# A change to a kernel

A Trainium2 kernel in raw Bass. Each change is traced through the code before it is run; then its result is given, and at the end why.

## The inputs

The reference program's inputs, by name, type and shape:

~~~text
x: float32 [16, 128, 256]
ctx_2048: float32 [16, 128, 256]
g_xattn: float32 [2]
g_ffn: float32 [2]
L0_xattn_Wq: float32 [256, 256]
L0_xattn_bq: float32 [256]
L0_xattn_Wkv: float32 [256, 512]
L0_xattn_bkv: float32 [512]
L0_xattn_Wp: float32 [256, 256]
L0_xattn_bp: float32 [256]
L0_ffn_w_norm: float32 [256]
L0_ffn_w_router: float32 [256, 32]
L0_ffn_w_gate: float32 [32, 256, 176]
L0_ffn_w_up: float32 [32, 256, 176]
L0_ffn_w_down: float32 [32, 176, 256]
L0_ffn_sw_gate: float32 [256, 704]
L0_ffn_sw_up: float32 [256, 704]
L0_ffn_sw_down: float32 [704, 256]
L0_ffn_w_shared_gate: float32 [256, 1]
L1_xattn_time_decay: float32 [256]
L1_xattn_time_first: float32 [256]
L1_ffn_gate_w: float32 [256, 8]
L1_ffn_w_gate: float32 [8, 256, 176]
L1_ffn_w_up: float32 [8, 256, 176]
L1_ffn_w_down: float32 [8, 176, 256]
L1_ffn_sw_gate: float32 [256, 352]
L1_ffn_sw_up: float32 [256, 352]
L1_ffn_sw_down: float32 [352, 256]
~~~

## The kernel

This version passes the check below. Parts that the changes do not touch are left out, as marked.

~~~python
from contextlib import ExitStack, contextmanager
import numpy as np
import concourse.bass as bass
from concourse import mybir
ALU = mybir.AluOpType
ACT = mybir.ActivationFunctionType
AX = mybir.AxisListType
F32 = mybir.dt.float32
BF16 = mybir.dt.bfloat16
F16 = mybir.dt.float16
U8 = mybir.dt.uint8
U16 = mybir.dt.uint16
U32 = mybir.dt.uint32
ds = bass.ds
P = 128
# ... lines 16 to 19 left out
class Mark:
    def __init__(self, name, rel, loop):
        self.name, self.rel, self.loop = name, rel, loop
# ... lines 23 to 25 left out
class Ledger:
    HEAD_START = 1024
    def __init__(self, nc, ctx):
        self.nc = nc
        self.engines = {"pe": nc.tensor, "dve": nc.vector, "act": nc.scalar, "pool": nc.gpsimd, "sp": nc.sync}
        self.sem = {n: ctx.enter_context(nc.semaphore(f"finished_{n}")) for n in ("pe", "dve", "act", "pool")}
        self.count = {n: self.HEAD_START for n in self.sem}
        self.loop = None
        self.loops = 0
        self.seen = {}
        for n in self.sem:
            self.engines[n].sem_inc(self.sem[n], self.HEAD_START)
    def done(self, name, instruction):
        self.count[name] += 1
        instruction.then_inc(self.sem[name], 1)
        return Mark(name, self.count[name], self.loop)
    def wait(self, waiter, marks, back=0):
        best = {}
        for m in marks:
            if m is None:
                continue
            key = (m.name, m.loop.number if m.loop else 0)
            if key not in best or best[key].rel < m.rel:
                best[key] = m
        for m in best.values():
            lp = m.loop
            if lp is None:
                known, value = m.rel, m.rel
            elif lp.open:
                known, value = None, lp.i * lp.per[m.name] + (lp.start[m.name] + m.rel - back * lp.per[m.name])
            else:
                known = value = lp.start[m.name] + (lp.n - 1) * lp.per[m.name] + m.rel
            key = (waiter, m.name)
            if known is not None:
                if self.seen.get(key, 0) >= known:
                    continue
                self.seen[key] = known
            else:
                key = (waiter, m.name, lp.number)
                if self.seen.get(key, -10**9) >= m.rel - back * lp.per[m.name]:
                    continue
                self.seen[key] = m.rel - back * lp.per[m.name]
            self.engines[waiter].wait_ge(self.sem[m.name], value)
    def run(self, name, after, build):
        self.wait(name, after)
        return self.done(name, build(self.engines[name]))
    @contextmanager
    def repeat(self, n, **per):
        per = {e: per.get(e, 0) for e in self.sem}
        start = dict(self.count)
        with self.nc.Fori(0, n) as i:
            self.loops += 1
            self.loop = Loop(self.loops, i, n, per, start)
            self.count = {e: 0 for e in self.sem}
            yield i
            assert self.count == per, f"counts in one iteration: {self.count}"
        self.loop.open = False
        self.loop = None
        self.count = {e: start[e] + n * per[e] for e in self.sem}
    def meet(self):
        marks = [Mark(n, self.count[n], None) for n in self.sem]
        for waiter in self.engines:
            self.wait(waiter, marks)
def program(nc, a, out, stop=None):
    x, ctx_in = a["x"], a["ctx_2048"]
    B, T, C = x.shape
    NT = B
    NTOK = NT * T
    H = 16
    HD = C // H
    CK = C // P
    NPAIR = H // 2
    KB = 64
    E0, K0, F0 = a["L0_ffn_w_gate"].shape[0], 4, a["L0_ffn_w_gate"].shape[2]
    CAP = 128
    FS0 = a["L0_ffn_sw_gate"].shape[1]
    E1, K1, F1 = a["L1_ffn_w_gate"].shape[0], 2, a["L1_ffn_w_gate"].shape[2]
    FS1 = a["L1_ffn_sw_gate"].shape[1]
    FC = F0 // 2
# ... lines 105 to 116 stand in the diff
            return whole.enter_context(nc.semaphore(name))
        def dve(after, build):
            return led.run("dve", after, build)
        def act(after, build):
            return led.run("act", after, build)
        def pool(after, build):
            return led.run("pool", after, build)
        def buffers(stack):
            return lambda name, shape, dt=F32: stack.enter_context(nc.sbuf_tensor(name, shape, dt))
        sb = buffers(whole)
        bank = whole.enter_context(nc.psum_tensor("bank", [P, 8, 512], F32))
        def flat(b0, b1):
            return bank[:, b0:b1, :].rearrange("p b n -> p (b n)")
        def matmuls(after, groups):
            led.wait("pe", after)
            for dst, terms in groups:
                for n, (lhsT, rhs) in enumerate(terms):
                    mm = nc.tensor.matmul(dst, lhsT, rhs, start=(n == 0), stop=(n == len(terms) - 1))
            return led.done("pe", mm)
        def transposes(after, pairs, ident):
            led.wait("pe", after)
            for dst, src in pairs:
                mm = nc.tensor.transpose(dst, src, ident)
            return led.done("pe", mm)
        def previous_iteration(waiter, *names):
            for n in names:
                led.wait(waiter, [Mark(n, led.loop.per[n], led.loop)], back=1)
        x_sb = sb("x_sb", [P, NT, C])
        ctxT = sb("ctxT", [P, CK, NTOK])
        ident = sb("ident", [P, P])
        ident_b = sb("ident_b", [P, P], BF16)
        ones_row = sb("ones_row", [1, P])
        eps_ln = sb("eps_ln", [P, 1])
        eps_rms = sb("eps_rms", [P, 1])
        gates = sb("gates", [P, 4])
        tgates = sb("tgates", [P, 4])
# ... lines 153 to 155 left out
        rstd = sb("rstd", [P, NT])
        nmr = sb("nmr", [P, NT])
        s_x = [sem(f"x_loaded_{g}") for g in range(NG)]
        s_ctx = [sem(f"ctx_loaded_{g}") for g in range(NG)]
        s_wa, s_wp, s_g = sem("attention_weights_loaded"), sem("projection_weights_loaded"), sem("gates_loaded")
        s_zero = sem("dispatched_rows_zeroed")
# ... lines 162 to 164 left out
        with ExitStack() as attention:
# ... lines 166 to 173 left out
            with ExitStack() as prepare:
                sp_ = buffers(prepare)
# ... lines 176 to 182 left out
                y1, y2 = sp_("y1", [P, G, C]), sp_("y2", [P, G, C])
                qint = sp_("qint", [P, G, C], BF16)
                qrep = sp_("qrep", [P, G, H, KB], BF16)
# ... lines 186 to 192 stand in the diff
                fetch_tokens(0)
                nc.sync.dma_start(wq[:], a["L0_xattn_Wq"].rearrange("(c p) n -> p c n", p=P)).then_inc(s_wa, 16)
                nc.sync.dma_start(bq_row[:], a["L0_xattn_bq"].rearrange("(a n) -> a n", a=1)).then_inc(s_wa, 16)
# ... lines 196 to 206 left out
                m_id = pool([m], lambda e: e.affine_select(out=ident[:], in_=ident[:], compare_op=ALU.not_equal, fill=1.0,
                                                           base=0, pattern=[[-1, P]], channel_multiplier=1))
                m_idb = pool([m_id], lambda e: e.tensor_copy(ident_b[:], ident[:]))
                pool([], lambda e: e.memset(ones_row[:], 1.0))
                m_pad = [pool([], lambda e: e.memset(qrep[:, :, :, 3 * HD:KB], 0.0)),
# ... lines 212 to 220 stand in the diff
                    return dve(ready, lambda e: e.bn_stats(stats[:, t, :], x_sb[:, t, :]))
                def layer_stats(m, t0=0, t1=NT):
                    led.wait("dve", [m])
# ... lines 224 to 236 left out
                led.wait("pe", [m_idb])
                led.wait("act", m_pad)
                led.wait("pool", m_pad)
                led.wait("dve", m_pad)
# ... lines 241 to 248 left out
                def inputs(g):
                    led.wait("dve", [M.get(("turn x", g - 1)), first_stats(0, G) if g == 0 else m_stats])
# ... lines 251 to 287 left out
                def quantise_q(g):
# ... lines 289 to 292 left out
                    led.wait("act", [m, M.get(("q back", g - 1, 3))])
# ... lines 294 to 314 left out
                def put_k(g, k, m, view):
                    first = g * G * P + (k // 2) * 2 * P + k % 2
# ... lines 317 to 347 left out
                for c in range(CK):
# ... lines 349 to 351 left out
                    for b in range(2):
                        view = bank[:, 2 * c + b, :].bitcast(BF16)
                        mt = transposes([mc], [(view[:, k * P:(k + 1) * P], vint[:, c, (8 * b + k) * P:(8 * b + k + 1) * P]) for k in range(8)], ident_b[:])
# ... lines 355 to 365 left out
            NBLK = NHEAD * NBLOCK
# ... lines 367 to 373 left out
            LEAD, BEHIND = 6 * NBLOCK, 5
# ... lines 375 to 449 left out
            def attention_vector(ve):
                for r in range(max(max(tile_end), NRED) + 1):
                    if r < NRED:
                        first = 3 * (r // 2) + 2 * (r % 2)
                        count = min(2 if r % 2 == 0 else 1, NBLK - first)
# ... lines 455 to 461 left out
                    if r in tile_end:
                        t = tile_end[r]
                        ve.wait_ge(s_rn, t + 1)
                        ve.reciprocal(rnorm[:, t % 2, :], rnorm[:, t % 2, :]).then_inc(s_rnv, 1)
                        ve.wait_ge(s_rnv, t + 1)
                        ve.wait_ge(s_val, H * (t + 1))
                        ve.tensor_tensor(attn[:, t, :].rearrange("p (h d) -> p h d", h=H),
                                         bank[:, 7, 0:C].rearrange("p (h d) -> p h d", h=H),
                                         rnorm[:, t % 2, :].unsqueeze(2).broadcast_to([P, H, HD]), ALU.mult).then_inc(s_ofree, 1)
            def attention_scalar(ac):
                for n in range(NHEAD):
                    t, h = divmod(n, H)
                    ac.wait_ge(s_bias, group_index[n] + 1)
                    if n >= 3:
                        ac.wait_ge(s_turn[n % 3], 16 * (n // 3))
                    if h == 0 and t >= 2:
                        ac.wait_ge(s_rn, t - 1)
                    for u in range(2):
                        ac.wait_ge(s_unit, 2 * n + u + 1)
                        ac.activation(weight8[:, n % 3, u * 1024:(u + 1) * 1024], unit[u], ACT.Exp, bias=bias[:, n:n + 1],
                                      scale=sq_all[:, n:n + 1], accum_out=norm[:, t % 2, h, u:u + 1]).then_inc(s_exp, 1)
            def pad_queries(sp, t):
                for parity in range(2):
                    rows = slice(KB * parity, KB * parity + KB)
                    sp.dma_start(query2[rows, t % 2, parity:H:2, :], qT_all[rows, :, t * P:(t + 1) * P]).then_inc(s_q2[t % 2], 16)
            def attention_sync(sp):
                sp.wait_ge(s_qz, 1)
                pad_queries(sp, 0)
                for n in range(NHEAD):
                    t, h = divmod(n, H)
                    if h == 1 and t + 1 < NT:
                        if t > 0:
                            sp.wait_ge(s_max, last_reduction(NBLOCK * H * t - 1) + 1)
                            sp.wait_ge(s_exp, 2 * H * t)
                        pad_queries(sp, t + 1)
                    sp.wait_ge(s_exp, 2 * n + 2)
                    if n >= 3:
                        sp.wait_ge(s_wide, n - 2)
                    sp.dma_start_transpose(turned8[:, n % 3, :, :], weight8[:, n % 3, :].bitcast(U16)).then_inc(s_turn[n % 3], 16)
            def make_biases(po, i):
                n0, k = group_of[i]
                sh = shift[:, n0:n0 + k]
                po.wait_ge(s_shift, i + 1)
                po.tensor_tensor(sh, sh, nsq_all[:, n0:n0 + k], ALU.mult).then_inc(s_scaled, 1)
                po.wait_ge(s_scaled, i + 1)
                po.tensor_scalar(bias[:, n0:n0 + k], sh, LN255, None, ALU.add).then_inc(s_bias, 1)
            def attention_pool(po):
                po.memset(query2[:], 0.0).then_inc(s_qz, 1)
                for i in range(3):
                    make_biases(po, i)
                for n in range(NHEAD):
                    if n % 4 == 3 and n // 4 + 3 < len(group_of):
                        make_biases(po, n // 4 + 3)
                    po.wait_ge(s_turn[n % 3], 16 * (n // 3 + 1))
                    if n >= 3:
                        po.wait_ge(s_val, n - 2)
# ... lines 518 to 520 left out
                    if h == H - 1:
                        if t >= 2:
                            po.wait_ge(s_ofree, t - 1)
                        po.wait_ge(s_exp, 2 * (n + 1))
                        po.tensor_tensor(rnorm[:, t % 2, :], norm[:, t % 2, :, 0], norm[:, t % 2, :, 1], ALU.add).then_inc(s_rn, 1)
# ... lines 526 to 542 left out
            for g in range(NG):
# ... lines 544 to 552 left out
                for k in range(G):
                    last_stats = tile_stats(g * G + k, [added[g]])
            led.meet()
        def turn_and_route(make, rows, destT, w=None, n=0, logits=None):
            made = {g: make(g) for g in range(2)}
            read, copied = {}, {}
# ... lines 559 to 573 left out
        def load(s, dst, src):
            nc.sync.dma_start(dst, src).then_inc(s, 16)
# ... lines 576 to 583 left out
                mh = dve([ms, mu, free["hidden"]], lambda e: e.tensor_tensor(hT[0:w, c, :], sil[0:w, b, :], bank[0:w, 2 + b, :], ALU.mult))
# ... lines 585 to 588 left out
        def top_experts(sr, logits, E, K, tag, ready):
            pr = sr(tag + "pr", [P, NT, E])
            top8, idx8 = sr(tag + "top8", [P, NT, 8]), sr(tag + "idx8", [P, NT, 8], U32)
# ... lines 592 to 602 left out
            led.wait("dve", [m])
            for t in range(NT):
                m = dve([], lambda e: e.max(top8[:, t, :], pr[:, t, :]))
            led.wait("dve", [m])
            for t in range(NT):
                m = dve([], lambda e: e.max_index(idx8[:, t, :], top8[:, t, :], pr[:, t, :]))
            m = dve([m], lambda e: e.tensor_copy(idxf[:].rearrange("p (t k) -> p t k", k=K), idx8[:, :, 0:K]))
# ... lines 610 to 616 stand in the diff
            first, slot = s(tag + "first", [P, E]), s(tag + "slot", [P, NT, E])
            picked, destf = s(tag + "picked", [P, NT * K, E]), s(tag + "destf", [P, NT * K])
            mc = pool([], lambda e: e.memset(every[:], 1.0))
            mc = pool([mc], lambda e: e.affine_select(out=before[:], in_=every[:], compare_op=ALU.is_gt, fill=0.0, base=0,
                                                      pattern=[[1, P]], channel_multiplier=-1))
            top8, hot, m = top_experts(s, logits, E, K, tag, ready)
# ... lines 623 to 638 left out
            place = bank[:, 7, 0:NT * E].rearrange("p (t e) -> p t e", e=E)
# ... lines 640 to 646 left out
            else:
                nblocks = owner.shape[1]
# ... lines 649 to 662 left out
                mp = dve([mp], lambda e: e.tensor_scalar(own[:], own[:], float(E - 1), None, ALU.min))
                dve([mp], lambda e: e.tensor_copy(owner, own[:]))
                m = dve([m, mf], lambda e: e.tensor_tensor(slot[:], place, first[:].unsqueeze(1).broadcast_to([P, NT, E]), ALU.add))
# ... lines 666 to 682 stand in the diff
                                                 in_=rows[:, t, :], in_offset=None, bounds_check=target.shape[0] - 1,
                                                 oob_is_err=False).then_inc(s_done, 16)
        def shared_block(i, xT, gate_w, up_w, down_w, widths, hT, sil, acc, gate, before_acc, between):
# ... lines 686 to 690 left out
            led.wait("dve", before_acc)
            for k in range(G):
                src = flat(4, 6)[:, k * C:(k + 1) * C]
                if gate is None:
                    m2 = dve([m], lambda e: e.tensor_copy(acc[:, i * G + k, :], src))
                else:
# ... lines 697 to 795 stand in the diff
                    for t in range(first, first + G):
                        last = tile_stats(t, [last])
                return last
            m = shared(2, between=lambda: add(0))
# ... lines 800 to 806 stand in the diff
        NW0 = len(WID0)
        with ExitStack() as ffn:
# ... lines 809 to 827 stand in the diff
                sqr = sr("sqr", [P, 2, C])
                load(s_wn, wn[:], a["L0_ffn_w_norm"].partition_broadcast(P))
                load(s_wn, wrt[:, :, 0:E0], a["L0_ffn_w_router"].rearrange("(c p) n -> p c n", p=P))
# ... lines 831 to 834 left out
                     pool([], lambda e: e.memset(swd[:, NW0 - 1, :], 0.0))]
                led.wait("sp", m)
                load(s_wf, swg[:, :, 0:FS0], a["L0_ffn_sw_gate"].rearrange("(c p) n -> p c n", p=P))
# ... lines 838 to 843 stand in the diff
                    m = dve([], lambda e: e.tensor_scalar(acc[:, t, :], x_sb[:, t, :], rstd[:, t:t + 1], nmr[:, t:t + 1], ALU.mult, ALU.add))
                    m2 = act([m] + ([m2] if t >= 2 else []), lambda e: e.activation(sqr[:, t % 2, :], acc[:, t, :], ACT.Square, accum_out=ss[:, t:t + 1]))
                m = act([m2], lambda e: e.activation(ss[:], ss[:], ACT.Sqrt, bias=eps_rms[:], scale=1.0 / C))
                m_r = dve([m], lambda e: e.reciprocal(rinv[:], ss[:]))
                nc.vector.wait_ge(s_wn, 48)
                nc.tensor.wait_ge(s_wn, 48)
# ... lines 850 to 860 stand in the diff
                m_sg = dve([m], lambda e: e.reciprocal(sgate[:], sgate[:]))
                nc.gpsimd.wait_ge(s_zero, 16 * ZEROED)
                dispatch(s_scatter, put, K0, rows0, dispatched, m_d)
                nc.tensor.wait_ge(s_wf, 64)
                with led.repeat(2, pe=13, act=6, dve=10) as i:
                    previous_iteration("pe", "act", "dve")
                    previous_iteration("act", "dve")
                    previous_iteration("dve", "pe")
                    shared0(i, [m_sg])
                led.meet()
# ... lines 871 to 894 stand in the diff
        with ExitStack() as mixing:
            sm = buffers(mixing)
            kc = sm("kc", [P, CK, NTOK])
# ... lines 898 to 926 left out
            m_d, m_skv = {}, {}
# ... lines 928 to 934 left out
            m_n = {}
# ... lines 936 to 942 left out
            for g in range(NG):
# ... lines 944 to 950 left out
                for k in range(G):
                    last_stats = tile_stats(g * G + k, [added["mixed", g]])
            led.meet()
        s_w1, s_v1 = sem("ffn1_weights_loaded"), sem("ffn1_router_loaded")
        s_scatter1 = sem("rows_dispatched_1")
        s_out = sem("output_stored")
        WID1 = [P] * (FS1 // P) + ([FS1 % P] if FS1 % P else [])
        with ExitStack() as ffn1:
# ... lines 959 to 965 stand in the diff
            v1g, v1u = s1("v1g", [P, CK, FS1]), s1("v1u", [P, CK, FS1])
            v1d = s1("v1d", [P, len(WID1), C])
            hT1, sil1 = s1("hT1", [P, len(WID1), 512]), s1("sil1", [P, 2, 512])
            def shared1(i, before_acc=(), between=None):
                return shared_block(i, xT1, lambda c, k: v1g[:, k, c * P:c * P + WID1[c]], lambda c, k: v1u[:, k, c * P:c * P + WID1[c]],
# ... lines 971 to 977 stand in the diff
                load(s_v1, v1u[:], a["L1_ffn_sw_up"].rearrange("(c p) n -> p c n", p=P))
                for c, w in enumerate(WID1):
                    load(s_v1, v1d[0:w, c, :], a["L1_ffn_sw_down"][c * P:c * P + w, :])
                for e in range(E1):
                    load(s_w1, w1gu[:, e, :, 0:F1], a["L1_ffn_w_gate"][e].rearrange("(c p) n -> p c n", p=P))
                    load(s_w1, w1gu[:, e, :, F1:], a["L1_ffn_w_up"][e].rearrange("(c p) n -> p c n", p=P))
                    load(s_w1, w1d[:, e, :, :], a["L1_ffn_w_down"][e].rearrange("(c p) n -> p c n", p=FC))
                nc.tensor.wait_ge(s_v1, 16 * (3 + len(WID1)))
# ... lines 986 to 992 stand in the diff
                    previous_iteration("act", "dve")
                    previous_iteration("dve", "pe")
                    shared1(i)
                led.meet()
                for e in ("sp", "pool"):
# ... lines 998 to 1016 stand in the diff
    import numpy as _np
    import concourse.bacc as _bacc
    from concourse.bass_utils import run_bass_kernel_spmd as _run
# ... lines 1020 to 1028 left out
~~~

## The check

Each version is built for the chip and then run in the instruction-level simulator with its race detector on. The run must end, and the outputs must be finite and agree with the reference within bounds. A version can fail by a data race, a semaphore race, a deadlock, NaN or inf, wrong values, a read of memory that it has not written, or a refusal by the build. The simulator fills memory that was never written with NaN and refuses most reads of bytes that still belong to an earlier tile.

## Change 1, to the kernel above

~~~diff
--- before.py
+++ after.py
@@ -105,12 +105,15 @@
     G = 4
     NG = NT // G
     assert T == P and F0 == F1 and CK == 2 and NTOK == 2048
-    dispatched = nc.dram_tensor("dispatched_rows", [E0 * CAP, C], F32).ap()
-    answered = nc.dram_tensor("answered_rows", [E0 * CAP, C], F32).ap()
+    W_AT, D_AT, ID_AT = C, C + 4, C + 8
+    RW = C + 9
+    NSUM = NTOK + 512
+    dispatched = nc.dram_tensor("dispatched_rows", [E0 * CAP, RW], F32).ap()
+    sums = [nc.dram_tensor(f"expert_sums_{k}", [NSUM, C], F32).ap() for k in range(2)]
     NBLOCKS1 = -(-(NTOK * K1 // P + E1) // 8) * 8
-    dispatched1 = nc.dram_tensor("dispatched_rows_1", [NBLOCKS1 * P, C], F32).ap()
-    answered1 = nc.dram_tensor("answered_rows_1", [NBLOCKS1 * P, C], F32).ap()
-    ZEROED = (E0 * CAP + NBLOCKS1 * P) // 512
+    dispatched1 = nc.dram_tensor("dispatched_rows_1", [NBLOCKS1 * P, RW], F32).ap()
+    sums1 = [nc.dram_tensor(f"expert_sums_1_{k}", [NSUM, C], F32).ap() for k in range(2)]
+    ZEROED = (E0 * CAP + NBLOCKS1 * P + 4 * NSUM) // 512
     with ExitStack() as whole:
         led = Ledger(nc, whole)
         def sem(name):
@@ -186,7 +189,7 @@
                 ksplit = sp_("ksplit", [P, G, H, KB], BF16)
                 small = sp_("small", [P, 3, G * H])
                 vmax = sp_("vmax", [P, CK, NG])
-                zeros = sp_("zeros", [P, 1024])
+                zeros = sp_("zeros", [P, 4, RW])
                 def fetch_tokens(g):
                     nc.sync.dma_start(x_sb[:, g * G:(g + 1) * G, :], xr[:, g * G:(g + 1) * G, :]).then_inc(s_x[g], 16)
                     nc.scalar.dma_start(ctx_sb[:, g * G:(g + 1) * G, :], cr[:, g * G:(g + 1) * G, :]).then_inc(s_ctx[g], 16)
@@ -212,9 +215,13 @@
                          pool([], lambda e: e.memset(ksplit[:, :, :, 3 * HD:KB], 0.0))]
                 m_z = pool([], lambda e: e.memset(zeros[:], 0.0))
                 led.wait("sp", [m_z])
+                for rows in [t[512 * r:512 * (r + 1), :] for t in sums + sums1 for r in range(NSUM // 512)]:
+                    nc.sync.dma_start(rows.rearrange("(p f) c -> p f c", p=P), zeros[:, :, 0:C]).then_inc(s_zero, 16)
+                m_z = pool([m_z], lambda e: e.iota(zeros[:, :, ID_AT].bitcast(U32), pattern=[[1, 4]], base=NTOK, channel_multiplier=4))
+                led.wait("sp", [m_z])
                 for rows in [dispatched[512 * r:512 * (r + 1), :] for r in range(E0 * CAP // 512)] + \
                             [dispatched1[512 * r:512 * (r + 1), :] for r in range(NBLOCKS1 * P // 512)]:
-                    nc.sync.dma_start(rows.rearrange("(p f) c -> p (f c)", p=P), zeros[:]).then_inc(s_zero, 16)
+                    nc.sync.dma_start(rows.rearrange("(p f) c -> p f c", p=P), zeros[:]).then_inc(s_zero, 16)
                 m_eps = dve([], lambda e: e.memset(eps_ln[:], LN_EPS))
                 dve([], lambda e: e.memset(eps_rms[:], RMS_EPS))
                 def tile_stats(t, ready):
@@ -610,7 +617,7 @@
             m = dve([m, mi], lambda e: e.tensor_tensor(hot[:], iota_f[:].unsqueeze(1).broadcast_to([P, NT * K, E]),
                                                        idxf[:].unsqueeze(2).broadcast_to([P, NT * K, E]), ALU.is_equal))
             return top8, hot, m
-        def route(tag, stack, logits, E, K, ready, capacity, dest, wts, owner=None, put=None):
+        def route(tag, stack, logits, E, K, ready, capacity, put, rows, owner=None):
             s = buffers(stack)
             before, every = s(tag + "before", [P, P], BF16), s(tag + "every", [P, P], BF16)
             mask, prefix = s(tag + "mask", [P, NT, E], BF16), s(tag + "prefix", [P, 2, NT, E], BF16)
@@ -666,17 +673,14 @@
             m = dve([m], lambda e: e.tensor_tensor(picked[:].rearrange("p (t k) e -> p t k e", k=K), hot4,
                                                    slot[:].unsqueeze(2).broadcast_to([P, NT, K, E]), ALU.mult))
             m = dve([m], lambda e: e.tensor_reduce(destf[:], picked[:], AX.X, ALU.add))
-            m_r = m
-            m_d = dve([m], lambda e: e.tensor_copy((dest if put is None else put)[:].rearrange("p t k -> p (t k)"), destf[:]))
-            if capacity is not None:
-                dve([m_r], lambda e: e.tensor_scalar(dest[:].rearrange("p t k -> p (t k)"), destf[:], float(E * capacity - 1), None, ALU.min))
-                m = dve([m], lambda e: e.scalar_tensor_tensor(wts[:], destf[:].rearrange("p (t k) -> p t k", k=K), float(E * capacity),
-                                                              top8[:, :, 0:K], ALU.is_lt, ALU.mult))
-            else:
-                m = dve([], lambda e: e.tensor_copy(wts[:], top8[:, :, 0:K]))
-            return m_d
+            m_v = pool([], lambda e: e.memset(rows[:, :, W_AT:ID_AT], 0.0))
+            m_n = pool([], lambda e: e.iota(rows[:, :, ID_AT].bitcast(U32), pattern=[[P, NT]], base=0, channel_multiplier=1))
+            m_t = dve([m, m_v], lambda e: e.tensor_copy(rows[:, :, D_AT:D_AT + K], destf[:].rearrange("p (t k) -> p t k", k=K)))
+            m_w = dve([], lambda e: e.tensor_copy(rows[:, :, W_AT:W_AT + K], top8[:, :, 0:K]))
+            m_d = dve([m], lambda e: e.tensor_copy(put[:].rearrange("p t k -> p (t k)"), destf[:]))
+            return [m_n, m_t, m_w, m_d]
         def dispatch(s_done, dest, K, rows, target, m_d):
-            led.wait("pool", [m_d])
+            led.wait("pool", m_d)
             for t in range(NT):
                 for k in range(K):
                     nc.gpsimd.indirect_dma_start(out=target, out_offset=bass.IndirectOffsetOnAxis(ap=dest[:, t, k:k + 1], axis=0),
@@ -697,99 +701,151 @@
                     m2 = dve([m], lambda e: e.scalar_tensor_tensor(acc[:, i * G + k, :], src, gate[:, ds(i * G + k, 1)],
                                                                    acc[:, i * G + k, :], ALU.mult, ALU.add))
             return m2
-        def expert_blocks(tag, stack, nblocks, source, target, load_weights, weights):
+        def expert_stage(tag, stack, nblocks, K, source, sums, weights, load_weights=None):
             s_ = buffers(stack)
-            SLOTS, STORES, TURN, F2 = 8, 4, 8, 2 * F0
-            erow, erowT = s_(tag + "erow", [P, SLOTS, C]), s_(tag + "erowT", [P, 2, CK, P])
-            esil, eh, ehT = s_(tag + "esil", [P, 2, F0]), s_(tag + "eh", [P, 2, F0]), s_(tag + "ehT", [FC, 2, 2, P])
+            SLOTS, STORES, F2 = 8, 4, 2 * F0
+            erow, erowT = s_(tag + "erow", [P, SLOTS, RW]), s_(tag + "erowT", [P, 2, CK * P])
+            esil, eh, ehT = s_(tag + "esil", [P, 2, F0]), s_(tag + "eh", [P, 2, F0]), s_(tag + "ehT", [FC, 2, 2 * P])
             yrow = s_(tag + "yrow", [P, STORES, C])
-            s_ew = [sem(f"{tag}expert_loaded_{s}") for s in range(SLOTS)]
-            s_ey = [sem(f"{tag}answer_stored_{s}") for s in range(STORES)]
-            for s in range(STORES):
-                nc.scalar.nop().then_inc(s_ey[s], 16)
-            order = []
-            for s in range(TURN + 2):
-                order += [("rows", s + 1)] if s + 1 < TURN else []
-                order += [("hidden", s)] if s < TURN else []
-                order += [("turn", s - 1)] if 0 <= s - 1 < TURN else []
-                order += [("answer", s - 2)] if 0 <= s - 2 < TURN else []
-            order = [("rows", 0)] + order
-            makes = {"rows": (("pe", "rows read"), ("act", "rowsT")), "hidden": (("pe", "hidden"), ("act", "silu"), ("dve", "h")),
-                     "turn": (("pe", "turn"), ("dve", "hT")), "answer": (("pe", "answer"), ("act", "y"))}
-            count, place = {"pe": 0, "act": 0, "dve": 0}, {}
-            for what, s in order:
-                for engine, step in makes[what]:
-                    count[engine] += 1
-                    place[step, s] = (engine, count[engine])
-            with led.repeat(nblocks // TURN, **count) as i:
-                m = {}
-                def need(waiter, *steps):
-                    for step, s in steps:
-                        if s >= 0:
-                            led.wait(waiter, [m[step, s]])
-                        else:
-                            engine, rel = place[step, s + TURN]
-                            led.wait(waiter, [Mark(engine, rel, led.loop)], back=1)
-                def fetch(s):
-                    need("sp", ("answer", s - SLOTS))
-                    load(s_ew[s % SLOTS], erow[:, s % SLOTS, :], source[ds((i * TURN + s) * P, P), :])
-                    return 16 * (1 + load_weights(s % SLOTS, i * TURN + s, s_ew[s % SLOTS]))
-                def rows(s):
-                    n = fetched.pop(s)
-                    nc.tensor.wait_ge(s_ew[s % SLOTS], n)
-                    nc.tensor.nop().then_inc(s_ew[s % SLOTS], -n)
-                    need("pe", ("rowsT", s - 2))
-                    mt = transposes([], [(bank[:, s % 2, c * P:(c + 1) * P], erow[:, s % SLOTS, c * P:(c + 1) * P]) for c in range(CK)], ident[:])
-                    need("act", ("hidden", s - 2))
-                    m["rowsT", s] = act([mt], lambda e: e.copy(erowT[:, s % 2, :, :].rearrange("p c n -> p (c n)"), bank[:, s % 2, 0:CK * P]))
-                def hidden(s):
-                    gate_up, _ = weights(s % SLOTS, i * TURN + s)
-                    need("pe", ("rowsT", s), ("h", s - 2))
-                    m["hidden", s] = matmuls([], [(bank[:, 2 + s % 2, 0:F2], [(erowT[:, s % 2, k, :], gate_up(k)) for k in range(CK)])])
-                    need("act", ("hidden", s), ("h", s - 2))
-                    m["silu", s] = act([], lambda e: e.activation(esil[:, s % 2, :], bank[:, 2 + s % 2, 0:F0], ACT.Silu))
-                    need("dve", ("silu", s), ("turn", s - 2))
-                    m["h", s] = dve([], lambda e: e.tensor_tensor(eh[:, s % 2, :], esil[:, s % 2, :], bank[:, 2 + s % 2, F0:F2], ALU.mult))
-                def turn(s):
-                    need("pe", ("h", s), ("hT", s - 2))
-                    m["turn", s] = transposes([], [(bank[0:FC, 4 + s % 2, c * P:(c + 1) * P], eh[:, s % 2, c * FC:(c + 1) * FC]) for c in range(2)], ident[:])
-                    need("dve", ("turn", s), ("answer", s - 2))
-                    m["hT", s] = dve([], lambda e: e.tensor_copy(ehT[:, s % 2, :, :].rearrange("p c n -> p (c n)"), bank[0:FC, 4 + s % 2, 0:2 * P]))
-                def answer(s):
-                    _, down = weights(s % SLOTS, i * TURN + s)
-                    need("pe", ("hT", s), ("y", s - 2))
-                    m["answer", s] = matmuls([], [(bank[:, 6 + s % 2, 0:C], [(ehT[:, s % 2, c, :], down(c)) for c in range(2)])])
-                    nc.scalar.wait_ge(s_ey[s % STORES], 16)
-                    nc.scalar.nop().then_inc(s_ey[s % STORES], -16)
-                    m["y", s] = act([m["answer", s]], lambda e: e.copy(yrow[:, s % STORES, :], bank[:, 6 + s % 2, 0:C]))
-                    led.wait("act", [m["y", s]])
-                    nc.scalar.dma_start(target[ds((i * TURN + s) * P, P), :], yrow[:, s % STORES, :]).then_inc(s_ey[s % STORES], 16)
-                fetched = {s: fetch(s) for s in range(SLOTS)}
-                for what, s in order:
-                    {"rows": rows, "hidden": hidden, "turn": turn, "answer": answer}[what](s)
-            for s in range(STORES):
-                nc.scalar.wait_ge(s_ey[s], 16)
-            act([], lambda e: e.copy(mark[:], eps_ln[:]))
-        def combine(tag, stack, K, source, dest, wts, acc, tgate, shared, store=None):
+            slot_i, slot_no = s_(tag + "slot_i", [P, nblocks], U32), s_(tag + "slot_no", [P, nblocks])
+            chosen, share = s_(tag + "chosen", [P, 2, K]), s_(tag + "share", [P, nblocks])
+            s_row = [sem(f"{tag}rows_fetched_{k}") for k in range(SLOTS)]
+            s_turned, s_rowsT = sem(tag + "rows_turned"), sem(tag + "turned_rows_copied")
+            s_hid, s_sil, s_h = sem(tag + "gate_up_ready"), sem(tag + "silu_ready"), sem(tag + "hidden_ready")
+            s_hturn, s_hT = sem(tag + "hidden_turned"), sem(tag + "turned_hidden_copied")
+            s_ans, s_y, s_share = sem(tag + "answers_ready"), sem(tag + "answers_weighted"), sem(tag + "shares_ready")
+            s_add = [sem(f"{tag}answers_added_{k}") for k in range(2)]
+            s_slots = sem(tag + "slot_numbers_ready")
+            def added_by(block):
+                return s_add[block % 2], 16 * (block // 2 + 1)
+            def expert_sync(sp):
+                for b in range(nblocks):
+                    k = b % SLOTS
+                    if b >= SLOTS:
+                        sp.wait_ge(s_turned, b - SLOTS + 1)
+                        sp.wait_ge(s_share, b - SLOTS + 1)
+                        sp.wait_ge(*added_by(b - SLOTS))
+                    sp.dma_start(erow[:, k, :], source[b * P:(b + 1) * P, :]).then_inc(s_row[k], 16)
+                    if load_weights:
+                        if b >= SLOTS:
+                            sp.wait_ge(s_ans, b - SLOTS + 1)
+                        load_weights(sp, b)
+            def expert_tensor(pe):
+                def turn_rows(b):
+                    pe.wait_ge(s_row[b % SLOTS], 16 * (b // SLOTS + 1))
+                    if b >= 2:
+                        pe.wait_ge(s_rowsT, b - 1)
+                    for c in range(CK):
+                        mm = pe.transpose(bank[:, b % 2, c * P:(c + 1) * P], erow[:, b % SLOTS, c * P:(c + 1) * P], ident[:])
+                    mm.then_inc(s_turned, 1)
+                def hidden(b):
+                    gate_up, _ = weights(b)
+                    pe.wait_ge(s_rowsT, b + 1)
+                    if b >= 2:
+                        pe.wait_ge(s_h, b - 1)
+                    for c in range(CK):
+                        mm = pe.matmul(bank[:, 2 + b % 2, 0:F2], erowT[:, b % 2, c * P:(c + 1) * P], gate_up(c), start=(c == 0), stop=(c == CK - 1))
+                    mm.then_inc(s_hid, 1)
+                def turn_hidden(b):
+                    pe.wait_ge(s_h, b + 1)
+                    if b >= 2:
+                        pe.wait_ge(s_hT, b - 1)
+                    for c in range(2):
+                        mm = pe.transpose(bank[0:FC, 4 + b % 2, c * P:(c + 1) * P], eh[:, b % 2, c * FC:(c + 1) * FC], ident[:])
+                    mm.then_inc(s_hturn, 1)
+                def answer(b):
+                    _, down = weights(b)
+                    pe.wait_ge(s_hT, b + 1)
+                    if b >= 2:
+                        pe.wait_ge(s_y, b - 1)
+                    for c in range(2):
+                        mm = pe.matmul(bank[:, 6 + b % 2, 0:C], ehT[:, b % 2, c * P:(c + 1) * P], down(c), start=(c == 0), stop=(c == 1))
+                    mm.then_inc(s_ans, 1)
+                turn_rows(0)
+                for i in range(nblocks + 2):
+                    if i + 1 < nblocks:
+                        turn_rows(i + 1)
+                    if i < nblocks:
+                        hidden(i)
+                    if 0 <= i - 1 < nblocks:
+                        turn_hidden(i - 1)
+                    if i >= 2:
+                        answer(i - 2)
+            def expert_scalar(ac):
+                def copy_rows(b):
+                    ac.wait_ge(s_turned, b + 1)
+                    if b >= 2:
+                        ac.wait_ge(s_hid, b - 1)
+                    ac.activation(erowT[:, b % 2, :], bank[:, b % 2, 0:CK * P], ACT.Copy).then_inc(s_rowsT, 1)
+                copy_rows(0)
+                for i in range(nblocks + 2):
+                    if i + 1 < nblocks:
+                        copy_rows(i + 1)
+                    if i < nblocks:
+                        ac.wait_ge(s_hid, i + 1)
+                        if i >= 2:
+                            ac.wait_ge(s_h, i - 1)
+                        ac.activation(esil[:, i % 2, :], bank[:, 2 + i % 2, 0:F0], ACT.Silu).then_inc(s_sil, 1)
+                    if i >= 2:
+                        b = i - 2
+                        ac.wait_ge(s_ans, b + 1)
+                        ac.wait_ge(s_share, b + 1)
+                        if b >= STORES:
+                            ac.wait_ge(*added_by(b - STORES))
+                        ac.activation(yrow[:, b % STORES, :], bank[:, 6 + b % 2, 0:C], ACT.Copy, scale=share[:, b:b + 1]).then_inc(s_y, 1)
+            def expert_vector(ve):
+                ve.wait_ge(s_slots, 2)
+                for i in range(nblocks + 1):
+                    if i < nblocks:
+                        r = erow[:, i % SLOTS, :]
+                        ve.wait_ge(s_row[i % SLOTS], 16 * (i // SLOTS + 1))
+                        ve.scalar_tensor_tensor(chosen[:, i % 2, :], r[:, D_AT:D_AT + K], slot_no[:, i:i + 1], r[:, W_AT:W_AT + K],
+                                                ALU.is_equal, ALU.mult, accum_out=share[:, i:i + 1]).then_inc(s_share, 1)
+                    if i >= 1:
+                        b = i - 1
+                        ve.wait_ge(s_hturn, b + 1)
+                        if b >= 2:
+                            ve.wait_ge(s_ans, b - 1)
+                        ve.tensor_copy(ehT[:, b % 2, :], bank[0:FC, 4 + b % 2, 0:2 * P]).then_inc(s_hT, 1)
+                    if i < nblocks:
+                        ve.wait_ge(s_sil, i + 1)
+                        if i >= 2:
+                            ve.wait_ge(s_hturn, i - 1)
+                        ve.tensor_tensor(eh[:, i % 2, :], esil[:, i % 2, :], bank[:, 2 + i % 2, F0:F2], ALU.mult).then_inc(s_h, 1)
+            def expert_pool(po):
+                po.iota(slot_i[:], pattern=[[P, nblocks]], base=0, channel_multiplier=1).then_inc(s_slots, 1)
+                po.wait_ge(s_slots, 1)
+                po.tensor_copy(slot_no[:], slot_i[:]).then_inc(s_slots, 1)
+                for b in range(nblocks):
+                    po.wait_ge(s_row[b % SLOTS], 16 * (b // SLOTS + 1))
+                    po.wait_ge(s_y, b + 1)
+                    if b >= 2:
+                        po.wait_ge(*added_by(b - 2))
+                    po.indirect_dma_start(out=sums[b % 2], out_offset=bass.IndirectOffsetOnAxis(ap=erow[:, b % SLOTS, ID_AT:ID_AT + 1].bitcast(U32), axis=0),
+                                          in_=yrow[:, b % STORES, :], in_offset=None, compute_op=ALU.add).then_inc(s_add[b % 2], 16)
+            expert_sync(nc.sync)
+            expert_tensor(nc.tensor)
+            expert_scalar(nc.scalar)
+            expert_vector(nc.vector)
+            expert_pool(nc.gpsimd)
+            for e in (nc.sync, nc.tensor, nc.scalar, nc.vector, nc.gpsimd):
+                e.wait_ge(*added_by(nblocks - 2))
+                e.wait_ge(*added_by(nblocks - 1))
+        def combine(tag, stack, sums, acc, tgate, shared, store=None):
             s_ = buffers(stack)
-            got = s_(tag + "got", [P, NT, K, C])
-            s_got = [sem(f"{tag}answers_fetched_{t}") for t in range(NT)]
-            for t in range(NT):
-                for k in range(K):
-                    nc.gpsimd.indirect_dma_start(out=got[:, t, k, :], out_offset=None, in_=source,
-                                                 in_offset=bass.IndirectOffsetOnAxis(ap=dest[:, t, k:k + 1], axis=0),
-                                                 bounds_check=source.shape[0] - 1, oob_is_err=False).then_inc(s_got[t], 16)
+            got = s_(tag + "got", [P, 2, NT, C])
+            s_got = [sem(f"{tag}sums_fetched_{g}") for g in range(NG)]
+            for g in range(NG):
+                for k in range(2):
+                    nc.sync.dma_start(got[:, k, g * G:(g + 1) * G, :], sums[k][g * G * P:(g + 1) * G * P, :].rearrange("(t p) c -> p t c", p=P)).then_inc(s_got[g], 16)
             def add(first, after=()):
-                m = {}
+                group = slice(first, first + G)
                 led.wait("dve", after)
+                nc.vector.wait_ge(s_got[first // G], 32)
+                m = dve([], lambda e: e.tensor_tensor(got[:, 0, group, :], got[:, 0, group, :], got[:, 1, group, :], ALU.add))
+                m = dve([m], lambda e: e.tensor_tensor(acc[:, group, :], acc[:, group, :], got[:, 0, group, :], ALU.add))
                 for t in range(first, first + G):
-                    nc.vector.wait_ge(s_got[t], 16 * K)
-                for k in range(K):
-                    for t in range(first, first + G):
-                        m[t] = dve([m.get(t)], lambda e: e.scalar_tensor_tensor(acc[:, t, :], got[:, t, k, :], wts[:, t, k:k + 1],
-                                                                                acc[:, t, :], ALU.mult, ALU.add))
-                for t in range(first, first + G):
-                    last = dve([m[t]], lambda e: e.scalar_tensor_tensor(x_sb[:, t, :], acc[:, t, :], tgate, x_sb[:, t, :], ALU.mult, ALU.add))
+                    last = dve([m], lambda e: e.scalar_tensor_tensor(x_sb[:, t, :], acc[:, t, :], tgate, x_sb[:, t, :], ALU.mult, ALU.add))
                 if store:
                     store(first, last)
                 else:
@@ -800,7 +856,6 @@
             add(G, [m])
             m = shared(3, between=lambda: add(2 * G))
             return add(3 * G, [m])
-        mark = sb("mark", [P, 1])
         s_wf, s_wn = sem("ffn0_weights_loaded"), sem("ffn0_norm_loaded")
         s_scatter = sem("rows_dispatched")
         WID0 = [P] * -(-FS0 // P)
@@ -809,19 +864,25 @@
             sf = buffers(ffn)
             acc = sf("acc", [P, NT, C])
             xT = sf("xT", [P, CK, NTOK])
-            dest = sf("dest", [P, NT, K0], U32)
-            wts = sf("wts", [P, NT, K0])
             sgate = sf("sgate", [P, NT])
             swg, swu = sf("swg", [P, CK, NW0 * P]), sf("swu", [P, CK, NW0 * P])
             swd = sf("swd", [P, NW0, C])
             hT, sil = sf("hT", [P, NW0, 512]), sf("sil", [P, 2, 512])
+            WSLOTS = 8
+            wgu, wdn = sf("wgu", [P, WSLOTS, CK, 2, F0]), sf("wdn", [FC, WSLOTS, 2, C])
+            s_ew = [sem(f"expert_weights_loaded_{k}") for k in range(WSLOTS)]
+            def load_expert(sp, e):
+                k = e % WSLOTS
+                sp.dma_start(wgu[:, k, :, 0, :], a["L0_ffn_w_gate"][e].rearrange("(c p) n -> p c n", p=P)).then_inc(s_ew[k], 16)
+                sp.dma_start(wgu[:, k, :, 1, :], a["L0_ffn_w_up"][e].rearrange("(c p) n -> p c n", p=P)).then_inc(s_ew[k], 16)
+                sp.dma_start(wdn[:, k, :, :], a["L0_ffn_w_down"][e].rearrange("(c p) n -> p c n", p=FC)).then_inc(s_ew[k], 16)
             def shared0(i, before_acc=(), between=None):
                 return shared_block(i, xT, lambda c, k: swg[:, k, c * P:(c + 1) * P], lambda c, k: swu[:, k, c * P:(c + 1) * P],
                                     lambda c: swd[:, c, :], WID0, hT, sil, acc, sgate, list(before_acc), between)
             with ExitStack() as routing:
                 sr = buffers(routing)
                 put = sr("put", [P, NT, K0], U32)
-                rows0 = sr("rows0", [P, NT, C])
+                rows0 = sr("rows0", [P, NT, RW])
                 logits = sr("logits", [P, NT, E0 + 1])
                 wrt, wn = sr("wrt", [P, CK, E0 + 1]), sr("wn", [P, C])
                 ss, rinv = sr("ss", [P, NT]), sr("rinv", [P, NT])
@@ -838,6 +899,8 @@
                 load(s_wf, swu[:, :, 0:FS0], a["L0_ffn_sw_up"].rearrange("(c p) n -> p c n", p=P))
                 load(s_wf, swd[:, 0:FS0 // P, :], a["L0_ffn_sw_down"][0:full, :].rearrange("(c p) n -> p c n", p=P))
                 load(s_wf, swd[0:FS0 - full, FS0 // P, :], a["L0_ffn_sw_down"][full:, :])
+                for e in range(WSLOTS):
+                    load_expert(nc.sync, e)
                 m_stats = layer_stats(last_stats)
                 led.wait("dve", [m_stats])
                 for t in range(NT):
@@ -850,11 +913,11 @@
                 led.wait("dve", [m_r])
                 def scaled(g):
                     for t in range(g * G, (g + 1) * G):
-                        m = dve([], lambda e: e.scalar_tensor_tensor(rows0[:, t, :], acc[:, t, :], rinv[:, t:t + 1], wn[:], ALU.mult, ALU.mult))
+                        m = dve([], lambda e: e.scalar_tensor_tensor(rows0[:, t, 0:C], acc[:, t, :], rinv[:, t:t + 1], wn[:], ALU.mult, ALU.mult))
                     return m
                 turn_and_route(scaled, rows0, xT, wrt, E0 + 1, logits)
                 led.meet()
-                m_d = route("r0_", routing, logits[:, :, 0:E0], E0, K0, [], CAP, dest, wts, put=put)
+                m_d = route("r0_", routing, logits[:, :, 0:E0], E0, K0, [], CAP, put, rows0)
                 m = dve([], lambda e: e.tensor_scalar(sgate[:], logits[:, :, E0], -1.0, 87.0, ALU.mult, ALU.min))
                 m = act([m], lambda e: e.activation(sgate[:], sgate[:], ACT.Exp))
                 m = dve([m], lambda e: e.tensor_scalar(sgate[:], sgate[:], 1.0, None, ALU.add))
@@ -871,24 +934,22 @@
                 for e in ("sp", "pool"):
                     led.engines[e].wait_ge(s_scatter, 16 * NT * K0)
             with ExitStack() as experts:
-                se = buffers(experts)
-                wgu, wdn = se("wgu", [P, 8, CK, 2, F0]), se("wdn", [FC, 8, 2, C])
-                def load_expert(s, e, signal):
-                    load(signal, wgu[:, s, :, 0, :], a["L0_ffn_w_gate"][e].rearrange("(c p) n -> p c n", p=P))
-                    load(signal, wgu[:, s, :, 1, :], a["L0_ffn_w_up"][e].rearrange("(c p) n -> p c n", p=P))
-                    load(signal, wdn[:, s, :, :], a["L0_ffn_w_down"][e].rearrange("(c p) n -> p c n", p=FC))
-                    return 3
-                expert_blocks("x0_", experts, E0, dispatched, answered, load_expert,
-                              lambda s, e: (lambda k: wgu[:, s, k, :, :].rearrange("p u n -> p (u n)"), lambda c: wdn[:, s, c, :]))
+                def weights0(b):
+                    nc.tensor.wait_ge(s_ew[b % WSLOTS], 48 * (b // WSLOTS + 1))
+                    return (lambda c: wgu[:, b % WSLOTS, c, :, :].rearrange("p u n -> p (u n)")), (lambda c: wdn[:, b % WSLOTS, c, :])
+                def load_later(sp, b):
+                    if b >= WSLOTS:
+                        load_expert(sp, b)
+                expert_stage("x0_", experts, E0, K0, dispatched, sums, weights0, load_later)
                 led.meet()
             with ExitStack() as combining:
-                last_stats = combine("c0_", combining, K0, answered, dest, wts, acc, tgates[:, 2:3], shared0)
+                last_stats = combine("c0_", combining, sums, acc, tgates[:, 2:3], shared0)
                 led.meet()
         def normalised(rows, m_stats):
             led.wait("dve", [m_stats])
             def make(g):
                 for t in range(g * G, (g + 1) * G):
-                    m = dve([], lambda e: e.tensor_scalar(rows[:, t, :], x_sb[:, t, :], rstd[:, t:t + 1], nmr[:, t:t + 1], ALU.mult, ALU.add))
+                    m = dve([], lambda e: e.tensor_scalar(rows[:, t, 0:C], x_sb[:, t, :], rstd[:, t:t + 1], nmr[:, t:t + 1], ALU.mult, ALU.add))
                 return m
             return make
         s_td = sem("decay_weights_loaded")
@@ -959,7 +1020,7 @@
             s1 = buffers(ffn1)
             acc1 = s1("acc1", [P, NT, C])
             xT1 = s1("xT1", [P, CK, NTOK])
-            dest1, wts1 = s1("dest1", [P, NT, K1], U32), s1("wts1", [P, NT, K1])
+            dest1 = s1("dest1", [P, NT, K1], U32)
             owner = s1("owner", [P, NBLOCKS1], U32)
             w1gu = s1("w1gu", [P, E1, CK, 2 * F1])
             w1d = s1("w1d", [FC, E1, 2, C])
@@ -971,7 +1032,7 @@
                                     lambda c: v1d[0:WID1[c], c, :], WID1, hT1, sil1, acc1, None, list(before_acc), between)
             with ExitStack() as routing1:
                 sr = buffers(routing1)
-                rows1 = sr("rows1", [P, NT, C])
+                rows1 = sr("rows1", [P, NT, RW])
                 w1r, logits1 = sr("w1r", [P, CK, E1]), sr("logits1", [P, NT, E1])
                 load(s_v1, w1r[:], a["L1_ffn_gate_w"].rearrange("(c p) n -> p c n", p=P))
                 load(s_v1, v1g[:], a["L1_ffn_sw_gate"].rearrange("(c p) n -> p c n", p=P))
@@ -986,7 +1047,7 @@
                 m_stats = layer_stats(last_stats)
                 turn_and_route(normalised(rows1, m_stats), rows1, xT1, w1r, E1, logits1)
                 led.meet()
-                m_d = route("r1_", routing1, logits1[:], E1, K1, [], None, dest1, wts1, owner[:])
+                m_d = route("r1_", routing1, logits1[:], E1, K1, [], None, dest1, rows1, owner[:])
                 dispatch(s_scatter1, dest1, K1, rows1, dispatched1, m_d)
                 with led.repeat(2, pe=7, act=3, dve=7) as i:
                     previous_iteration("pe", "act", "dve")
@@ -998,19 +1059,16 @@
                     led.engines[e].wait_ge(s_scatter1, 16 * NT * K1)
             with ExitStack() as experts1:
                 nc.tensor.wait_ge(s_w1, 16 * 3 * E1)
-                expert_of = {}
-                def weights1(s, block):
-                    if s not in expert_of or expert_of[s][0] is not led.loop or expert_of[s][2] == 2:
-                        expert_of[s] = [led.loop, nc.tensor.value_load(owner[0:1, ds(block, 1)], min_val=0, max_val=E1 - 1), 0]
-                    expert_of[s][2] += 1
-                    r = expert_of[s][1]
-                    return lambda k: w1gu[:, r, k, :], lambda c: w1d[:, r, c, :]
-                expert_blocks("x1_", experts1, NBLOCKS1, dispatched1, answered1, lambda s, block, signal: 0, weights1)
+                def weights1(b):
+                    r = nc.tensor.value_load(owner[0:1, b:b + 1], min_val=0, max_val=E1 - 1)
+                    return (lambda c: w1gu[:, r, c, :]), (lambda c: w1d[:, r, c, :])
+                expert_stage("x1_", experts1, NBLOCKS1, K1, dispatched1, sums1, weights1)
                 led.meet()
+            with ExitStack() as combining1:
                 def store(t, m):
                     led.wait("sp", [m])
                     nc.sync.dma_start(outr[:, t:t + G, :], x_sb[:, t:t + G, :]).then_inc(s_out, 16)
-                combine("c1_", experts1, K1, answered1, dest1, wts1, acc1, tgates[:, 3:4], shared1, store)
+                combine("c1_", combining1, sums1, acc1, tgates[:, 3:4], shared1, store)
                 nc.sync.wait_ge(s_out, 16 * NG)
                 led.meet()
 def kernel(**inputs):
~~~

### Trace

1. The diff, hunk by hunk.
- DRAM rows widen to `RW = C + 9`; `sums` and `sums1` (two tensors each, `NSUM` rows) replace the `answered` tensors; `ZEROED` grows.
- `zeros` becomes `[P, 4, RW]`.
- New zeroing DMAs for the sums on `s_zero`, then a GpSimd `iota` into `zeros[:, :, ID_AT]`, then the dispatched-row DMAs.
- `route` writes weights, destinations and token ids into columns `W_AT..ID_AT` of `rows`; `dispatch` takes a list of marks.
- `expert_stage` replaces `expert_blocks`: unrolled, own semaphores, banks 0 to 7, accumulating scatter into `sums[b % 2]`.
- `combine` loads both sums on `s_got[g]`.
- `mark`, `dest`, `wts` go; `wgu`, `wdn`, `s_ew` move to the `ffn` scope with an early load of 8 experts.
- `rows0`, `rows1` widen; `weights0`, `weights1`, `combining1` are new.

2. Numbers. `CK == 2` gives C = 256, so `W_AT` = 256, `D_AT` = 260, `ID_AT` = 264, `RW` = 265. `NSUM` = 2560, five chunks of 512 rows per tensor, 20 DMAs for four tensors. `4 * NSUM // 512` = 20, so `ZEROED` matches the number of DMAs on `s_zero`.

3. The zeroing block, in program order.
- GpSimd: `m_z = pool([], ... memset(zeros[:], 0.0))` writes all 265 columns.
- SP: `led.wait("sp", [m_z])`, then 20 DMAs that read `zeros[:, :, 0:C]`, columns 0 to 255.
- GpSimd: `pool([m_z], ... iota(zeros[:, :, ID_AT]...))` writes column 264 after waiting on the memset only.
Does the iota overwrite bytes that the 20 DMAs in flight read? Per row the DMAs read bytes 0 to 1023 and the iota writes bytes 1056 to 1059. They are disjoint. The second group reads `zeros[:]` behind `led.wait("sp", [m_z])` with the new mark. The iota values are 2048 + 4p + f, up to 2559, inside `NSUM` and unique within any 128-row block, since a block lies in one 512-row chunk.

4. Who waits for the zeroing? `nc.gpsimd.wait_ge(s_zero, 16 * ZEROED)` is the full count and stands before `dispatch`; every accumulating scatter is issued later by GpSimd. The release of `zeros` at the end of `prepare` lies in lines left out, so that order cannot be traced.

5. `route`. `m_v` clears columns 256 to 263, `m_n` writes column 264 with t·128 + p. `m_t` waits on `[m, m_v]`. `m_w = dve([], ...)` writes columns 256 to 256+K−1, which `m_v` also wrote. Is it ordered? It follows `m_t` on VectorE, whose queue the Trainium skill (PSUM — Partial Sum Buffer) calls strict FIFO, and the wait on `m_v` precedes `m_t`. Its read of `top8` follows the wait on `m`, a later VectorE mark than the `max` writes. `m_t` and `m_w` write different columns. `dispatch` waits on `[m_n, m_t, m_w, m_d]`; the ledger keeps the highest mark per engine, and `m_n` is later than `m_v`. The scatter reads `rows[:, t, :]`, now 265 wide, as is the target. All columns have a writer.

6. Early weight load. `load_expert(nc.sync, e)` for e = 0..7 gives each `s_ew[k]` 48. `weights0(b)` waits for `48 * (b // 8 + 1)`: 48 for b = 0, 96 for b = 8. The reload for b = 8 sits behind `sp.wait_ge(s_ans, 1)`, so `answer(0)` is done, and TensorE passed its wait for 48 before that. Some buffers stand in lines left out, so the space total cannot be formed; `wgu` and `wdn` now live beside the routing buffers, while `erow` grows by 288 bytes.

7. `erow` slots. Fetch b = 8 overwrites slot 0 after `s_turned >= 1`, `s_share >= 1` and `added_by(0)` = `s_add[0] >= 16`, which cover the three readers of block 0: transposes, share, scatter offsets. Can a different increment meet the `s_add[0] >= 16` wait? Block 2's scatter is issued only after `po.wait_ge(*added_by(0))`, so the 16 can come from block 0 alone. For b = 13: `added_by(5)` = `s_add[1] >= 48`; block 7's scatter is issued after the same value. One DMA per `s_add` is in flight at a time, which also orders the accumulations into each `sums` tensor. Waiters on `s_row[0] >= 16` are TensorE, VectorE and GpSimd, each of them behind the three waits of fetch 8.

8. PSUM banks, b = 2. `turn_rows(2)` writes bank 0 after `s_rowsT >= 1`, the copy of block 0. `hidden(2)` writes bank 2 after `s_h >= 1`, and that product waited on `s_sil >= 1`. ScalarE and VectorE both read bank 2, ordered by `ve.wait_ge(s_sil, i + 1)`. `turn_hidden(2)` waits on `s_hT >= 1` for bank 4, `answer(2)` on `s_y >= 1` for bank 6. SBUF reuse: `erowT` by `s_hid, b - 1`, `esil` by `s_h, i - 1`, `eh` by `s_hturn, i - 1`, `ehT` by `s_ans, b - 1`, `yrow` by `added_by(b - STORES)`.

9. Cycles. TensorE trip i runs rows(i+1), hidden(i), turn(i−1), answer(i−2). VectorE trip i runs share(i), hT(i−1), h(i). hT(i−1) needs turn(i−1) and answer(i−3); turn(i−1) needs h(i−1) from the previous VectorE trip. ScalarE's y(i−2) needs the scatter of i−6. Fetch b needs block b−8 finished, far behind. On the last trips VectorE's i = nblocks does hT(nblocks−1) and TensorE's i = nblocks+1 does the last answer. Every wait points backwards.

10. `chosen[:, i % 2, :]`. Trip i writes it on VectorE through `scalar_tensor_tensor(chosen[:, i % 2, :], ...)`, and trip i+2 writes the same bytes. What orders share(0) before share(2)? The old code and the new both wait for same-engine hazards elsewhere, as in `po.wait_ge(s_slots, 1)`; VectorE here never waits on `s_share`. Before share(2) it waits on `s_slots >= 2`, `s_row`, `s_sil >= 1`, `s_hturn >= 1`, `s_sil >= 2`. Silu(0) and silu(1) precede ScalarE's first `ac.wait_ge(s_share, 1)`, which comes in trip 2 after silu(2). `s_hturn >= 1` needs h(0) complete, and h(0) is later than share(0) on VectorE. So share(0), h(0), turn(0), the wait in trip 1, share(2) form a chain through `s_h` and `s_hturn`. In general share(i+2) follows `s_hturn >= i+1`, which implies h(i). The chain leans on h(i) completing after share(i) on a FIFO engine.

11. Values. Row p of block i has slot i·128 + p = `slot_no`. A filled row matches exactly its own destination; an unfilled row has weights 0 and a spare id. A token picks an expert once, so ids in a block are unique; in layer 1 this holds with one owner per block. Overflowed destinations are dropped at dispatch and add nothing, as the removed mask did.

12. New operands. A PSUM read with a pointer `scale` on ScalarE and an accumulate from GpSimd are legal; the Trainium skill (DMA: Bandwidth & Descriptors) ties accumulation to that queue. `weights1` now calls `value_load` twice per block, fully unrolled, at least 2 × 40 times, since `NBLOCKS1` is at least ⌈(32 + E1)/8⌉·8 = 40. The old body made 16 such loads. Each indexes a matmul operand through a register. The Trainium skill does not say how many are available, and the release of these registers is not printed.

13. The ending. All five engines wait for both last scatters, which covers the removed `mark` copy, and `combine` loads after that; `s_got[g] >= 32` is the full count.

14. Weighing. No printed line gives a certain race, hang or wrong value. Open risks are a refusal over 80 register loads or SBUF space, and the `chosen` rewrite. The riskiest new access is the accumulating scatter, closed by `po.wait_ge(*added_by(b - 2))`. The forecast is a pass, with a build refusal next.

Verdict before the run: it passes the check (chance of passing: 50 in 100).

### Result

The version passed the check. It also gave the right result on a Trainium2 chip.

## Why change 1 passed

A near version read memory that it had not written, or went out of bounds:

~~~text
RuntimeError: Attempt to read data for sbuf tensor rows1 (id: 125) accessed memory that's potentially conflicting with
  - sumkv (line 128, 
~~~

From that version to this one:

~~~diff
--- before.py
+++ after.py
@@ -674,6 +674,7 @@
                                                    slot[:].unsqueeze(2).broadcast_to([P, NT, K, E]), ALU.mult))
             m = dve([m], lambda e: e.tensor_reduce(destf[:], picked[:], AX.X, ALU.add))
+            m_v = pool([], lambda e: e.memset(rows[:, :, W_AT:ID_AT], 0.0))
             m_n = pool([], lambda e: e.iota(rows[:, :, ID_AT].bitcast(U32), pattern=[[P, NT]], base=0, channel_multiplier=1))
-            m_t = dve([m], lambda e: e.tensor_copy(rows[:, :, D_AT:D_AT + K], destf[:].rearrange("p (t k) -> p t k", k=K)))
+            m_t = dve([m, m_v], lambda e: e.tensor_copy(rows[:, :, D_AT:D_AT + K], destf[:].rearrange("p (t k) -> p t k", k=K)))
             m_w = dve([], lambda e: e.tensor_copy(rows[:, :, W_AT:W_AT + K], top8[:, :, 0:K]))
             m_d = dve([m], lambda e: e.tensor_copy(put[:].rearrange("p t k -> p (t k)"), destf[:]))
~~~

The weakest place is the widened row. `dispatch` sends `in_=rows[:, t, :]`, all `RW` = 265 columns, so each column needs a writer under the name `rows0` or `rows1` first. The simulator refuses most reads of bytes that still belong to an earlier tile; that rule comes from the check and the message.

With C = 256, `m_w` writes `W_AT:W_AT + K` from column 256, `m_t` writes `D_AT:D_AT + K` from 260, and `m_n` writes 264. In layer 0, K0 = 4 fills 256 to 263. In layer 1, K1 = 2 fills only 256, 257, 260 and 261.

`memset(rows[:, :, W_AT:ID_AT], 0.0)` writes the other four: 258, 259, 262, 263. `m_t = dve([m, m_v], ...)` puts it ahead of both VectorE copies, and `dispatch` waits on `m_n`, a later GpSimd mark.

The near version lacks this memset. Its message names `rows1`, not `rows0`, in conflict with `sumkv`, which fits the K = 2 gap. The message does not name the reader; it is likely the layer 1 dispatch DMA. `expert_stage` uses only K columns of each field, so the stale columns would likely not change results on a chip (not run).

The trace in hindsight. Step 5 decided it: it found `m_v`, its order before `m_t` and `m_w`, and a writer for every column, without noting that K1 = 2 makes the memset necessary. Step 14 ranked the accumulating scatter riskiest; the near version failed at the row read.

Step 12 is false in "The old body made 16 such loads": the old `weights1` loaded on the first of two calls per slot, so 8. Step 1 is false in calling `weights1` new: the old code had `def weights1(s, block)`, which the diff rewrites.

Steps 4 and 6 rested on left-out lines, and step 12 on how many registers are available. The pass settles the doubts on SBUF space, the `value_load` count and the release of `zeros`, and the race detector accepted the `chosen` chain of step 10.

To carry over. When a row gains fixed-width fields that are filled only up to a parameter such as K, and a DMA reads the whole row, list the written columns for each caller's value of K. Every remaining column needs a write under the new buffer's name, ordered before the read.
